# First raw-Bass version of a graph-attention block plus top-2 mixture-of-experts FFN, software-pipelined over 16 token blocks with hand-placed semaphores

A Trainium2 kernel in raw Bass, reviewed for correctness before it was run.

## The reference

~~~python
import numpy as np
import jax
import jax.numpy as jnp
def _softmax(x, axis=-1):
    return jax.nn.softmax(x, axis=axis)
def _gelu(x):
    return jax.nn.gelu(x, approximate=True)
def _silu(x):
    return jax.nn.silu(x)
def _sigmoid(x):
    return jax.nn.sigmoid(x)
def _layernorm(x, axis=-1, eps=1e-05):
    m = jnp.mean(x, axis=axis, keepdims=True)
    v = jnp.var(x, axis=axis, keepdims=True)
    return (x - m) / jnp.sqrt(v + eps)
def _scatter_add(tgt, idx, src, axis=0):
    return tgt.at[idx].add(src)
def _segment_sum(src, seg, n):
    return jax.ops.segment_sum(src, seg, n)
kernel_name = 'mk_adj_ffn_d1_adj_r2_36823b'
def setup_inputs(seed: int=0):
    np.random.seed(seed)
    _w = jnp.asarray
    def _rec_inputs():
        import jax
        import jax.numpy as jnp
        _gk = jax.random.key(seed)
        x = -0.0002928 + 1 * jax.random.normal(jax.random.fold_in(_gk, 1), (128, 64, 128), jnp.float32)
        _a = jax.random.bernoulli(jax.random.fold_in(_gk, 2), 0.125, (64, 64))
        _a = jnp.logical_or(_a, jnp.swapaxes(_a, -1, -2))
        _a = jnp.logical_or(_a, jnp.eye(64, dtype=bool))
        adj = _a.astype(jnp.int32)
        return (x, adj)
    x, adj = _rec_inputs()
    def _L0_gnn_setup():
        import jax, jax.numpy as jnp
        import numpy as np
        ALPHA = 0.2
        NEG_INF = -1000000000000.0
        key = jax.random.key(seed)
        k1, k2, k3, k4, k5 = jax.random.split(key, 5)
        B, N, C_in, C_out = (8, 1024, 128, 128)
        inp = jax.random.normal(k1, (B, N, C_in), dtype=jnp.float32)
        adj = jax.random.randint(k2, (N, N), 0, 2, dtype=jnp.int32)
        limit = 1.414 * np.sqrt(6.0 / (C_in + C_out))
        W1 = jax.random.uniform(k3, (C_in, C_out), jnp.float32, -limit, limit)
        W2 = jax.random.uniform(k4, (C_in, C_out), jnp.float32, -limit, limit)
        W3 = jax.random.uniform(k5, (C_in, C_out), jnp.float32, -limit, limit)
        return {'inp': inp, 'adj': adj, 'W1': W1, 'W2': W2, 'W3': W3}
    _L0_gnn_all = _L0_gnn_setup()
    _L0_gnn_in = {k: v for k, v in _L0_gnn_all.items() if k in ('W1', 'W2', 'W3')}
    del _L0_gnn_all
    def _L0_ffn_setup():
        import jax, jax.numpy as jnp
        import numpy as np
        N_EXPERTS = 8
        TOP_K = 2
        key = jax.random.key(seed)
        ks = jax.random.split(key, 5)
        B, T, C, E, H = (8, 1024, 128, 8, 341)
        scale = 1.0 / np.sqrt(C)
        return {'x': jax.random.normal(ks[0], (B, T, C), dtype=jnp.float32), 'router_w': jax.random.normal(ks[1], (E, C), dtype=jnp.float32) * scale, 'w1': jax.random.normal(ks[2], (E, H, C), dtype=jnp.float32) * scale, 'w2': jax.random.normal(ks[3], (E, C, H), dtype=jnp.float32) * (1.0 / np.sqrt(H)), 'w3': jax.random.normal(ks[4], (E, H, C), dtype=jnp.float32) * scale}
    _L0_ffn_all = _L0_ffn_setup()
    _L0_ffn_in = {k: v for k, v in _L0_ffn_all.items() if k in ('router_w', 'w1', 'w2', 'w3')}
    del _L0_ffn_all
    return {'x': x, 'adj': adj, 'L0_gnn_W1': _L0_gnn_in['W1'], 'L0_gnn_W2': _L0_gnn_in['W2'], 'L0_gnn_W3': _L0_gnn_in['W3'], 'L0_ffn_router_w': _L0_ffn_in['router_w'], 'L0_ffn_w1': _L0_ffn_in['w1'], 'L0_ffn_w2': _L0_ffn_in['w2'], 'L0_ffn_w3': _L0_ffn_in['w3']}
def reference(x, adj, L0_gnn_W1, L0_gnn_W2, L0_gnn_W3, L0_ffn_router_w, L0_ffn_w1, L0_ffn_w2, L0_ffn_w3):
    import jax
    import jax.numpy as jnp
    def _L0_gnn_ref(inp, adj, W1, W2, W3):
        import jax, jax.numpy as jnp
        import numpy as np
        ALPHA = 0.2
        NEG_INF = -1000000000000.0
        h1 = jnp.einsum('bnc,cd->bnd', inp, W1)
        h2 = jnp.einsum('bnc,cd->bnd', inp, W2)
        h3 = jnp.einsum('bnc,cd->bnd', inp, W3)
        e = jnp.einsum('bnd,bmd->bnm', h1, h2)
        e = jax.nn.leaky_relu(e, ALPHA)
        e = jnp.where(adj[None, :, :] > 0, e, NEG_INF)
        attention = jax.nn.softmax(e, axis=-1)
        h_prime = jnp.einsum('bnm,bmd->bnd', attention, h3)
        return jax.nn.relu(h_prime)
    def _L0_ffn_ref(x, router_w, w1, w2, w3):
        import jax, jax.numpy as jnp
        import numpy as np
        N_EXPERTS = 8
        TOP_K = 2
        B, T, C = x.shape
        flat = x.reshape(-1, C)
        logits = flat @ router_w.T
        probs = jax.nn.softmax(logits, axis=-1)
        topk_probs, topk_idx = jax.lax.top_k(probs, TOP_K)
        topk_probs = topk_probs / (jnp.sum(topk_probs, axis=-1, keepdims=True) + 1e-09)
        onehot = jax.nn.one_hot(topk_idx, N_EXPERTS, dtype=flat.dtype)
        gates = jnp.einsum('nk,nke->ne', topk_probs, onehot)
        h1 = jnp.einsum('nc,ehc->neh', flat, w1)
        h3 = jnp.einsum('nc,ehc->neh', flat, w3)
        h = jax.nn.silu(h1) * h3
        y = jnp.einsum('neh,ech->nec', h, w2)
        out = jnp.einsum('ne,nec->nc', gates, y)
        return out.reshape(B, T, C)
    x = x + _L0_gnn_ref(_layernorm(x, axis=-1), adj, L0_gnn_W1, L0_gnn_W2, L0_gnn_W3)
    x = x + _L0_ffn_ref(_layernorm(x, axis=-1), L0_ffn_router_w, L0_ffn_w1, L0_ffn_w2, L0_ffn_w3)
    return x
_drawn_inputs = setup_inputs
def setup_inputs(seed=0):
    import zlib
    import numpy as np
    out = dict(_drawn_inputs(seed))
    spreads = {}
    factors = {}
    for name, (base, spread) in spreads.items():
        noise = np.random.default_rng([zlib.crc32(name.encode()), seed]).standard_normal(out[name].shape)
        drawn = base * np.exp(spread * noise) if base else spread * noise
        out[name] = jnp.asarray(drawn.astype(out[name].dtype))
    for name, factor in factors.items():
        out[name] = (out[name] * factor).astype(out[name].dtype)
    return out
~~~

## The kernel

A first version; none has passed the check yet.

The kernel runs layernorm, masked graph attention, a second layernorm, top-2 routing and an eight-expert FFN over 16 blocks of 512 tokens. All five engines run hand-written programs. The FFN of block b overlaps the routing of block b+1 and the attention of block b+2, with even and odd blocks alternating between paired buffers. Large products use fp32r operands split into a coarse and a fine part, so three fast matmuls come close to fp32 accuracy. The hidden units are packed into 22 chunks of 128, and gates are spread over partitions through a small DRAM scratch.

~~~python
from contextlib import ExitStack
import concourse.bass as bass
from concourse import mybir
BATCH, N, C = 128, 64, 128
E, H = 8, 341
P = 128
T = BATCH * N
BT = 512
NB = T // BT
TI = BT // P
FULL = H // P
REST = H - FULL * P
PURE = E * FULL
MIXED = -(-E * REST // P)
CH = PURE + MIXED
LAG = 3
ALPHA, NEG, EPS, TOP_EPS = 0.2, 1e12, 1e-5, 1e-9
SEGMENTS = []
for _k in range(MIXED):
    _p = 0
    while _p < P:
        _e = min((_k * P + _p) // REST, E - 1)
        _end = P if _e == E - 1 else min(P, (_e + 1) * REST - _k * P)
        SEGMENTS.append((_k, _p, _end, _e))
        _p = _end
GATE_DMAS = 1 + len(SEGMENTS)
FIRST_HALF = 9
def kernel_body(nc, x, adj, gnn_w1T, gnn_w2T, gnn_w3, routerT, w1T, w3T, w2, outT):
    fp32, fp32r, i32 = mybir.dt.float32, mybir.dt.float32r, mybir.dt.int32
    ALU, ACT, X = mybir.AluOpType, mybir.ActivationFunctionType, mybir.AxisListType.X
    PE, DVE, SCA, POOL, SP = nc.tensor, nc.vector, nc.scalar, nc.gpsimd, nc.sync
    x_blocks = x.rearrange("(b t p) c -> p b t c", t=TI, p=P)
    gate_rows = [nc.dram_tensor(f"gate_rows{i}", (E, BT), fp32).ap() for i in range(2)]
    with ExitStack() as ctx:
        def sb(name, shape, dt=fp32):
            return ctx.enter_context(nc.sbuf_tensor(name, shape, dt))
        def pair(name, shape, dt=fp32, n=2):
            return [sb(f"{name}{i}", shape, dt) for i in range(n)]
        def bank(name):
            return ctx.enter_context(nc.psum_tensor(name, [P, BT], fp32))
        def sem(name):
            return ctx.enter_context(nc.semaphore(name))
        ident = sb("ident", [P, P])
        adj_sb = sb("adj_sb", [P, N], i32)
        mask = sb("mask", [P, TI, N])
        no_edge = sb("no_edge", [P, TI, N])
        earlier = sb("earlier", [P, TI, E, E])
        minus_half = sb("minus_half", [P, TI])
        g1T, g2T, g3 = sb("g1T", [P, C]), sb("g2T", [P, C]), sb("g3", [P, C])
        scores_w = sb("scores_w", [P, C])
        rw = sb("rw", [P, P])
        rw_hi, rw_lo = sb("rw_hi", [P, P], fp32r), sb("rw_lo", [P, P], fp32r)
        w1_hi, w1_lo = sb("w1_hi", [P, CH, P], fp32r), sb("w1_lo", [P, CH, P], fp32r)
        w3_hi, w3_lo = sb("w3_hi", [P, CH, P], fp32r), sb("w3_lo", [P, CH, P], fp32r)
        w2_hi, w2_lo = sb("w2_hi", [P, CH, P], fp32r), sb("w2_lo", [P, CH, P], fp32r)
        gate = pair("gate", [P, E + MIXED, BT])
        w1_in = gate[1][:, 0:6, :].rearrange("p a b -> p (a b)")[:, 0:CH * P].rearrange("p (c k) -> p c k", k=P)
        w3_in = gate[1][:, 6:12, :].rearrange("p a b -> p (a b)")[:, 0:CH * P].rearrange("p (c k) -> p c k", k=P)
        w2_in = gate[0][:, 0:6, :].rearrange("p a b -> p (a b)")[:, 0:CH * P].rearrange("p (c k) -> p c k", k=P)
        x_in = pair("x_in", [P, TI, C])
        stats = sb("stats", [P, TI, 6])
        mean_var = sb("mean_var", [P, TI, 2])
        var_eps = sb("var_eps", [P, TI])
        rstd = sb("rstd", [P, TI])
        xn = sb("xn", [P, TI, C])
        xnT = sb("xnT", [P, BT])
        qT = sb("qT", [P, BT])
        v = sb("v", [P, TI, C])
        small_e = sb("small_e", [P, TI, N])
        scores = sb("scores", [P, TI, N])
        row_max = sb("row_max", [P, TI])
        probs = sb("probs", [P, TI, P])
        row_sum = sb("row_sum", [P, TI])
        row_scale = sb("row_scale", [P, TI])
        probsT = sb("probsT", [P, TI, P])
        att = sb("att", [P, TI, C])
        x2 = pair("x2", [P, TI, C])
        xT_hi, xT_lo = pair("xT_hi", [P, BT], fp32r), pair("xT_lo", [P, BT], fp32r)
        logitsT = sb("logitsT", [E, BT])
        logits = sb("logits", [P, TI, E])
        top = sb("top", [P, TI])
        shifted = sb("shifted", [P, TI, E])
        expo = sb("expo", [P, TI, E])
        total = sb("total", [P, TI])
        prob = sb("prob", [P, TI, E])
        above = sb("above", [P, TI, E, E])
        tied = sb("tied", [P, TI, E, E])
        rank = sb("rank", [P, TI, E])
        gates = sb("gates", [P, TI, E])
        gatesT = sb("gatesT", [TI * E, P])
        act = pair("act", [P, BT])
        gated = pair("gated", [P, BT])
        hid = pair("hid", [P, BT])
        hid_hi, hid_lo = pair("hid_hi", [P, BT], fp32r, 4), pair("hid_lo", [P, BT], fp32r, 4)
        y_out = sb("y_out", [P, BT])
        h1_ps, h3_ps = [bank("h1_ps0"), bank("h1_ps1")], [bank("h3_ps0"), bank("h3_ps1")]
        y_ps = bank("y_ps")
        A, B = bank("att_ps0"), bank("att_ps1")
        gnn_in, adj_in, x_arrived = sem("gnn_in"), sem("adj_in"), sem("x_arrived")
        w1_arrived, w3_arrived, w2_arrived = sem("w1_arrived"), sem("w3_arrived"), sem("w2_arrived")
        pool_step, dve_step, sum_step = sem("pool_step"), sem("dve_step"), sem("sum_step")
        ident_set, consts_set, masks_set = sem("ident_set"), sem("consts_set"), sem("masks_set")
        wprod_ps, wprod_set = sem("wprod_ps"), sem("wprod_set")
        hi_split, lo_split_dve, lo_split_pool = sem("hi_split"), sem("lo_split_dve"), sem("lo_split_pool")
        moments1, rstd1, xn_set, xT_ps, xT_set = (sem(n) for n in ("moments1", "rstd1", "xn_set", "xT_ps", "xT_set"))
        q_ps, q_set, v_ps, v_set, e_ps = (sem(n) for n in ("q_ps", "q_set", "v_ps", "v_set", "e_ps"))
        small_set, leaky_set, masked_set, shifted_set = (sem(n) for n in ("small_set", "leaky_set", "masked_set", "shifted_set"))
        probs_set, scale_set, pT_ps, pT_set, pv_ps = (sem(n) for n in ("probs_set", "scale_set", "pT_ps", "pT_set", "pv_ps"))
        att_set, x2_set, moments2, rstd2, xn2_set = (sem(n) for n in ("att_set", "x2_set", "moments2", "rstd2", "xn2_set"))
        x2T_ps, xhi_set, xlo_set, lgT_ps, lgT_set = (sem(n) for n in ("x2T_ps", "xhi_set", "xlo_set", "lgT_ps", "lgT_set"))
        lg_ps, lg_shifted, lg_exp, gates_set, gT_ps = (sem(n) for n in ("lg_ps", "lg_shifted", "lg_exp", "gates_set", "gT_ps"))
        gT_set, rows_written, gate_loaded, lg_set = (sem(n) for n in ("gT_set", "rows_written", "gate_loaded", "lg_set"))
        h1_done, h3_done, act_set, gated_set = (sem(n) for n in ("h1_done", "h3_done", "act_set", "gated_set"))
        hid_set, hhi_set, hlo_set, w2_done = (sem(n) for n in ("hid_set", "hhi_set", "hlo_set", "w2_done"))
        y_set, out_stored = sem("y_set"), sem("out_stored")
        block = ctx.enter_context(nc.Block())
        def wait(eng, s, count):
            if not isinstance(count, int) or count > 0:
                eng.wait_ge(s, count)
        def over_blocks(eng, start, body):
            start()
            body(0, 0, True, True)
            with eng.Fori(0, (NB - 4) // 2) as i:
                body(i * 2 + 1, 1, True, True)
                body(i * 2 + 2, 0, True, True)
            body(NB - 3, 1, True, True)
            body(NB - 2, 0, True, False)
            body(NB - 1, 1, False, False)
        @block.sync
        def _(sp):
            def load_x(n, par):
                wait(sp, x2_set, n - 1)
                sp.dma_start(x_in[par][:], x_blocks[:, bass.ds(n, 1)].rearrange("p b t c -> p (b t) c")
                             if not isinstance(n, int) else x_blocks[:, n]).then_inc(x_arrived, 16)
            def load_gates(n, par):
                wait(sp, gate_loaded, (n - 1) * (16 * GATE_DMAS))
                sp.wait_ge(gT_set, n + 1)
                sp.dma_start(gate_rows[par].rearrange("e (t p) -> t e p", t=TI), gatesT[:]).then_inc(rows_written, 16)
                sp.wait_ge(rows_written, n * 16 + 16)
                wait(sp, gated_set, (n - 1) * CH)
                sp.dma_start(gate[par][:, 0:E, :].rearrange("p e t -> p (e t)"),
                             gate_rows[par].rearrange("e t -> (e t)").partition_broadcast(P)).then_inc(gate_loaded, 16)
                for k, p0, p1, e in SEGMENTS:
                    sp.dma_start(gate[par][p0:p1, E + k, :],
                                 gate_rows[par][e].partition_broadcast(p1 - p0)).then_inc(gate_loaded, 16)
            def store_out(n):
                sp.wait_ge(y_set, n + 1)
                sp.dma_start(outT[:, bass.ds(n * BT, BT)], y_out[:]).then_inc(out_stored, 16)
            def start():
                load_x(0, 0)
                sp.dma_start(g1T[:], gnn_w1T).then_inc(gnn_in, 16)
                sp.dma_start(g2T[:], gnn_w2T).then_inc(gnn_in, 16)
                sp.dma_start(g3[:], gnn_w3).then_inc(gnn_in, 16)
                sp.dma_start(rw[:], routerT).then_inc(gnn_in, 16)
                sp.dma_start(adj_sb[0:N, :], adj).then_inc(adj_in, 16)
                sp.dma_start(adj_sb[N:P, :], adj).then_inc(adj_in, 16)
                load_x(1, 1)
                sp.dma_start(w1_in, w1T.rearrange("c (k h) -> c k h", h=P)).then_inc(w1_arrived, 16)
                sp.dma_start(w3_in, w3T.rearrange("c (k h) -> c k h", h=P)).then_inc(w3_arrived, 16)
                sp.dma_start(w2_in, w2.rearrange("(k h) c -> h k c", h=P)).then_inc(w2_arrived, 16)
                sp.wait_ge(hi_split, 4)
                sp.wait_ge(lo_split_dve, 1)
                sp.wait_ge(lo_split_pool, 2)
                load_gates(0, 0)
            def body(b, par, second, first):
                if first:
                    load_x(b + 2, par)
                if not isinstance(b, int) or b > 0:
                    store_out(b - 1)
                if second:
                    load_gates(b + 1, 1 - par)
            over_blocks(sp, start, body)
            store_out(NB - 1)
            sp.wait_ge(out_stored, NB * 16)
        @block.tensor
        def _(pe):
            def split_product(out, hi_w, lo_w, hi_x, lo_x, start=True, stop=True):
                PE.matmul(out, hi_w, hi_x, start=start, stop=False, skip_group_check=True)
                PE.matmul(out, hi_w, lo_x, start=False, stop=False, skip_group_check=True)
                return PE.matmul(out, lo_w, hi_x, start=False, stop=stop, skip_group_check=True)
            def first_half(n, par, c):
                if c == 2:
                    pe.wait_ge(xn_set, n + 1)
                    wait(pe, lg_set, n)
                    for t in range(TI):
                        last = PE.transpose(A[:, t * P:(t + 1) * P], xn[:, t, :], ident[:])
                    last.then_inc(xT_ps, 1)
                if c == 4:
                    pe.wait_ge(xT_set, n + 1)
                    wait(pe, gT_set, n)
                    PE.matmul(B[:], scores_w[:], xnT[:], start=True, stop=True).then_inc(q_ps, 1)
                    for t in range(TI):
                        last = PE.matmul(A[:, t * P:(t + 1) * P], xnT[:, t * P:(t + 1) * P], g3[:],
                                         start=True, stop=True, skip_group_check=True)
                    last.then_inc(v_ps, 1)
                if c == 6:
                    pe.wait_ge(q_set, n + 1)
                    for t in range(TI):
                        for g in range(2):
                            at = t * P + g * N
                            last = PE.matmul(B[g * N:(g + 1) * N, t * N:(t + 1) * N], qT[:, at:at + N],
                                             xnT[:, at:at + N], start=True, stop=True, skip_group_check=True)
                    last.then_inc(e_ps, 1)
                if c == 10:
                    pe.wait_ge(probs_set, n + 1)
                    pe.wait_ge(v_set, n + 1)
                    for t in range(TI):
                        last = PE.transpose(A[:, t * P:(t + 1) * P], probs[:, t, :], ident[:])
                    last.then_inc(pT_ps, 1)
                if c == 12:
                    pe.wait_ge(pT_set, n + 1)
                    for t in range(TI):
                        last = PE.matmul(B[:, t * P:(t + 1) * P], probsT[:, t, :], v[:, t, :],
                                         start=True, stop=True, skip_group_check=True)
                    last.then_inc(pv_ps, 1)
            def second_half(n, par, c):
                if c == 2:
                    pe.wait_ge(xn2_set, n + 1)
                    for t in range(TI):
                        last = PE.transpose(A[:, t * P:(t + 1) * P], xn[:, t, :], ident[:])
                    last.then_inc(x2T_ps, 1)
                if c == 4:
                    pe.wait_ge(xlo_set, n + 1)
                    pe.wait_ge(att_set, n + 1)
                    split_product(B[:], rw_hi[:], rw_lo[:], xT_hi[par][:], xT_lo[par][:]).then_inc(lgT_ps, 1)
                if c == 5:
                    pe.wait_ge(lgT_set, n + 1)
                    for t in range(TI):
                        last = PE.transpose(A[:, t * E:(t + 1) * E], logitsT[:, t * P:(t + 1) * P],
                                            ident[0:E, 0:E])
                    last.then_inc(lg_ps, 1)
                if c == 8:
                    pe.wait_ge(gates_set, n + 1)
                    PE.transpose(B[0:TI * E, 0:P], gates[:].rearrange("p t e -> p (t e)"),
                                 ident[:]).then_inc(gT_ps, 1)
            def start():
                pe.wait_ge(gnn_in, 64)
                PE.matmul(B[:, 0:C], g1T[:], g2T[:], start=True, stop=True).then_inc(wprod_ps, 1)
                pe.wait_ge(ident_set, 1)
                pe.wait_ge(wprod_set, 1)
                for c in range(CH):
                    first_half(0, 0, c)
                for c in range(CH):
                    second_half(0, 0, c)
                for c in range(CH):
                    first_half(1, 1, c)
            def body(b, par, second, first):
                pe.wait_ge(xlo_set, b + 1)
                for c in range(CH):
                    g, i = b * CH + c, (par * CH + c)
                    if isinstance(b, int) and b == 0 and c == 0:
                        pe.wait_ge(lo_split_dve, 1)
                        pe.wait_ge(lo_split_pool, 1)
                    wait(pe, act_set, g - 1)
                    split_product(h1_ps[i % 2][:], w1_hi[:, c, :], w1_lo[:, c, :],
                                  xT_hi[par][:], xT_lo[par][:]).then_inc(h1_done, 1)
                    wait(pe, gated_set, g - 1)
                    split_product(h3_ps[i % 2][:], w3_hi[:, c, :], w3_lo[:, c, :],
                                  xT_hi[par][:], xT_lo[par][:]).then_inc(h3_done, 1)
                    if c >= LAG:
                        pe.wait_ge(hlo_set, g - LAG + 1)
                        if c == LAG:
                            if isinstance(b, int) and b == 0:
                                pe.wait_ge(lo_split_pool, 2)
                            wait(pe, y_set, b)
                        split_product(y_ps[:], w2_hi[:, c - LAG, :], w2_lo[:, c - LAG, :],
                                      hid_hi[(i - LAG) % 4][:], hid_lo[(i - LAG) % 4][:],
                                      start=(c == LAG), stop=False).then_inc(w2_done, 1)
                        if c == LAG:
                            for t in range(TI):
                                PE.matmul(y_ps[:, t * P:(t + 1) * P], x2[par][:, t, :], ident[:],
                                          start=False, stop=False, skip_group_check=True)
                    elif not isinstance(b, int) or b > 0:
                        tail_product(b, par, c)
                    if second:
                        second_half(b + 1, 1 - par, c)
                    if first and c >= FIRST_HALF:
                        first_half(b + 2, par, c - FIRST_HALF)
            def tail_product(b, par, c):
                g, i = b * CH + c - LAG, (par * CH + c - LAG) % 4
                k = CH - LAG + c
                pe.wait_ge(hlo_set, g + 1)
                split_product(y_ps[:], w2_hi[:, k, :], w2_lo[:, k, :], hid_hi[i][:], hid_lo[i][:],
                              start=False, stop=(k == CH - 1)).then_inc(w2_done, 1)
            over_blocks(pe, start, body)
            for c in range(LAG):
                tail_product(NB, 0, c)
        @block.scalar
        def _(sc):
            def first_half(n, par, c):
                if c == 3:
                    sc.wait_ge(xT_ps, n + 1)
                    SCA.activation(xnT[:], A[:], ACT.Copy).then_inc(xT_set, 1)
                if c == 5:
                    sc.wait_ge(v_ps, n + 1)
                    SCA.activation(v[:].rearrange("p t c -> p (t c)"), A[:], ACT.Copy).then_inc(v_set, 1)
                if c == 7:
                    sc.wait_ge(e_ps, n + 1)
                    SCA.activation(small_e[:].rearrange("p t c -> p (t c)"), B[:, 0:TI * N], ACT.Copy,
                                   scale=ALPHA).then_inc(small_set, 1)
                if c == 9:
                    sc.wait_ge(shifted_set, n + 1)
                    for g in range(2):
                        at = slice(g * N, (g + 1) * N)
                        last = SCA.activation(probs[at, :, at], scores[at, :, :], ACT.Exp)
                    last.then_inc(probs_set, 1)
                if c == 12:
                    sc.wait_ge(pv_ps, n + 1)
                    sc.wait_ge(scale_set, n + 1)
                    for t in range(TI):
                        last = SCA.activation(att[:, t, :], B[:, t * P:(t + 1) * P], ACT.Relu,
                                              scale=row_scale[:, t:t + 1])
                    last.then_inc(att_set, 1)
            def second_half(n, par, c):
                if c == 3:
                    sc.wait_ge(x2T_ps, n + 1)
                    SCA.activation(xT_hi[par][:], A[:], ACT.Copy).then_inc(xhi_set, 1)
                if c == 6:
                    sc.wait_ge(lg_shifted, n + 1)
                    SCA.activation(expo[:].rearrange("p t e -> p (t e)"),
                                   shifted[:].rearrange("p t e -> p (t e)"), ACT.Exp).then_inc(lg_exp, 1)
            def coarse(g, i):
                sc.wait_ge(hid_set, g + 1)
                wait(sc, w2_done, g - 3)
                SCA.activation(hid_hi[i % 4][:], hid[i % 2][:], ACT.Copy).then_inc(hhi_set, 1)
            def start():
                sc.wait_ge(wprod_ps, 1)
                SCA.activation(scores_w[:], B[:, 0:C], ACT.Copy).then_inc(wprod_set, 1)
                SCA.activation(rw_hi[:], rw[:], ACT.Copy).then_inc(hi_split, 1)
                sc.wait_ge(w1_arrived, 16)
                SCA.activation(w1_hi[:], w1_in, ACT.Copy).then_inc(hi_split, 1)
                for c in range(CH):
                    first_half(0, 0, c)
                    if c == 8:
                        sc.wait_ge(w3_arrived, 16)
                        SCA.activation(w3_hi[:], w3_in, ACT.Copy).then_inc(hi_split, 1)
                    if c == 10:
                        sc.wait_ge(w2_arrived, 16)
                        SCA.activation(w2_hi[:], w2_in, ACT.Copy).then_inc(hi_split, 1)
                for c in range(CH):
                    second_half(0, 0, c)
                for c in range(CH):
                    first_half(1, 1, c)
            def body(b, par, second, first):
                for c in range(CH):
                    g, i = b * CH + c, par * CH + c
                    sc.wait_ge(h1_done, g + 1)
                    wait(sc, hid_set, g - 1)
                    SCA.activation(act[i % 2][:], h1_ps[i % 2][:], ACT.Silu).then_inc(act_set, 1)
                    if not isinstance(g, int) or g > 0:
                        coarse(g - 1, i - 1)
                    if c == LAG and (not isinstance(b, int) or b > 0):
                        result(b - 1)
                    if second:
                        second_half(b + 1, 1 - par, c)
                    if first and c >= FIRST_HALF:
                        first_half(b + 2, par, c - FIRST_HALF)
            def result(n):
                sc.wait_ge(w2_done, n * CH + CH)
                wait(sc, out_stored, n * 16)
                SCA.activation(y_out[:], y_ps[:], ACT.Copy).then_inc(y_set, 1)
            over_blocks(sc, start, body)
            coarse(NB * CH - 1, 2 * CH - 1)
            result(NB - 1)
        @block.vector
        def _(dve):
            done = [0]
            STEPS1, STEPS2 = 2, 13
            STEPS = STEPS1 + STEPS2
            def step(instruction, base):
                done[0] += 1
                instruction.then_inc(dve_step, 1)
                dve.wait_ge(dve_step, base + done[0])
            def first_half(n, par, c):
                base = n * STEPS + 2
                if c == 0:
                    done[0] = 0
                    dve.wait_ge(x_arrived, n * 16 + 16)
                    wait(dve, rstd2, n)
                    for t in range(TI):
                        last = DVE.bn_stats(stats[:, t, :], x_in[par][:, t, :])
                    step(last, base)
                    for t in range(TI):
                        last = DVE.bn_aggr(mean_var[:, t, :], stats[:, t, :])
                    last.then_inc(moments1, 1)
                if c == 1:
                    dve.wait_ge(rstd1, n + 1)
                    wait(dve, x2T_ps, n)
                    for t in range(TI):
                        last = DVE.tensor_scalar(xn[:, t, :], x_in[par][:, t, :], mean_var[:, t, 0:1],
                                                 rstd[:, t:t + 1], ALU.subtract, ALU.mult)
                    last.then_inc(xn_set, 1)
                if c == 5:
                    dve.wait_ge(q_ps, n + 1)
                    DVE.tensor_copy(qT[:], B[:]).then_inc(q_set, 1)
                if c == 7:
                    dve.wait_ge(small_set, n + 1)
                    DVE.tensor_tensor(scores[:].rearrange("p t m -> p (t m)"), B[:, 0:TI * N],
                                      small_e[:].rearrange("p t m -> p (t m)"), ALU.max).then_inc(leaky_set, 1)
                if c == 8:
                    dve.wait_ge(masked_set, n + 1)
                    step(DVE.reduce_max(row_max[:], scores[:], axis=X), base)
                    DVE.tensor_tensor(scores[:], scores[:], row_max[:].unsqueeze(2).broadcast_to([P, TI, N]),
                                      ALU.subtract).then_inc(shifted_set, 1)
                if c == 10:
                    dve.wait_ge(probs_set, n + 1)
                    step2(DVE.reduce_sum(row_sum[:], probs[:], axis=X), n)
                    DVE.reciprocal(row_scale[:], row_sum[:]).then_inc(scale_set, 1)
                if c == 11:
                    dve.wait_ge(pT_ps, n + 1)
                    DVE.tensor_copy(probsT[:].rearrange("p t m -> p (t m)"), A[:]).then_inc(pT_set, 1)
            def step2(instruction, n):
                instruction.then_inc(sum_step, 1)
                dve.wait_ge(sum_step, n + 1)
            def second_half(n, par, c):
                base = n * STEPS + 2 + STEPS1
                if c == 0:
                    done[0] = 0
                    dve.wait_ge(x2_set, n + 1)
                    for t in range(TI):
                        last = DVE.bn_stats(stats[:, t, :], x2[par][:, t, :])
                    step(last, base)
                    for t in range(TI):
                        last = DVE.bn_aggr(mean_var[:, t, :], stats[:, t, :])
                    last.then_inc(moments2, 1)
                if c == 1:
                    dve.wait_ge(rstd2, n + 1)
                    for t in range(TI):
                        last = DVE.tensor_scalar(xn[:, t, :], x2[par][:, t, :], mean_var[:, t, 0:1],
                                                 rstd[:, t:t + 1], ALU.subtract, ALU.mult)
                    last.then_inc(xn2_set, 1)
                if c == 3:
                    dve.wait_ge(xhi_set, n + 1)
                    DVE.tensor_tensor(xT_lo[par][:], A[:], xT_hi[par][:].bitcast(fp32),
                                      ALU.subtract).then_inc(xlo_set, 1)
                if c == 5:
                    dve.wait_ge(lgT_ps, n + 1)
                    DVE.tensor_copy(logitsT[:], B[0:E, :]).then_inc(lgT_set, 1)
                if c == 6:
                    dve.wait_ge(lg_ps, n + 1)
                    ins = DVE.tensor_copy(logits[:].rearrange("p t e -> p (t e)"), A[:, 0:TI * E])
                    ins.then_inc(lg_set, 1)
                    dve.wait_ge(lg_set, n + 1)
                    step(DVE.reduce_max(top[:], logits[:], axis=X), base)
                    DVE.tensor_tensor(shifted[:], logits[:], top[:].unsqueeze(2).broadcast_to([P, TI, E]),
                                      ALU.subtract).then_inc(lg_shifted, 1)
                if c == 7:
                    dve.wait_ge(lg_exp, n + 1)
                    per_token = lambda a: a[:].unsqueeze(2).broadcast_to([P, TI, E])
                    this = prob[:].unsqueeze(3).broadcast_to([P, TI, E, E])
                    other = prob[:].unsqueeze(2).broadcast_to([P, TI, E, E])
                    step(DVE.reduce_sum(total[:], expo[:], axis=X), base)
                    step(DVE.reciprocal(top[:], total[:]), base)
                    step(DVE.tensor_tensor(prob[:], expo[:], per_token(top), ALU.mult), base)
                    DVE.tensor_tensor(above[:], other, this, ALU.is_gt)
                    step(DVE.tensor_tensor(tied[:], other, this, ALU.is_equal), base)
                    step(DVE.tensor_tensor(tied[:], tied[:], earlier[:], ALU.mult), base)
                    step(DVE.tensor_tensor(above[:], above[:], tied[:], ALU.add), base)
                    step(DVE.reduce_sum(rank[:], above[:], axis=X), base)
                    step(DVE.scalar_tensor_tensor(gates[:], rank[:], 1.5, prob[:], ALU.is_lt, ALU.mult), base)
                    step(DVE.reduce_sum(total[:], gates[:], axis=X), base)
                    step(DVE.tensor_scalar_add(total[:], total[:], TOP_EPS), base)
                    step(DVE.reciprocal(top[:], total[:]), base)
                    DVE.tensor_tensor(gates[:], gates[:], per_token(top), ALU.mult).then_inc(gates_set, 1)
                if c == 9:
                    dve.wait_ge(gT_ps, n + 1)
                    wait(dve, rows_written, n * 16)
                    DVE.tensor_copy(gatesT[:], B[0:TI * E, 0:P]).then_inc(gT_set, 1)
            def fine(g, i):
                dve.wait_ge(hhi_set, g + 1)
                DVE.tensor_tensor(hid_lo[i % 4][:], hid[i % 2][:], hid_hi[i % 4][:].bitcast(fp32),
                                  ALU.subtract).then_inc(hlo_set, 1)
            def start():
                done[0] = 0
                dve.wait_ge(adj_in, 32)
                edges = adj_sb[:].unsqueeze(1).broadcast_to([P, TI, N])
                step(DVE.tensor_scalar(mask[:], edges, 0.0, None, ALU.is_gt), 0)
                step(DVE.tensor_scalar(no_edge[:], mask[:], -1.0, NEG, ALU.add, ALU.mult), 0)
                DVE.memset(probs[:], 0.0).then_inc(masks_set, 1)
                for c in range(CH):
                    if c == 2:
                        dve.wait_ge(hi_split, 2)
                        DVE.tensor_tensor(rw_lo[:], rw[:], rw_hi[:].bitcast(fp32), ALU.subtract)
                        DVE.tensor_tensor(w1_lo[:], w1_in, w1_hi[:].bitcast(fp32),
                                          ALU.subtract).then_inc(lo_split_dve, 1)
                    first_half(0, 0, c)
                dve.wait_ge(consts_set, 1)
                for c in range(CH):
                    second_half(0, 0, c)
                for c in range(CH):
                    first_half(1, 1, c)
            def body(b, par, second, first):
                dve.wait_ge(gate_loaded, (b + 1) * (16 * GATE_DMAS))
                for c in range(CH):
                    g, i = b * CH + c, par * CH + c
                    weight = c // FULL if c < PURE else E + c - PURE
                    dve.wait_ge(h3_done, g + 1)
                    wait(dve, hid_set, g - 1)
                    DVE.tensor_tensor(gated[i % 2][:], h3_ps[i % 2][:], gate[par][:, weight, :],
                                      ALU.mult).then_inc(gated_set, 1)
                    if not isinstance(g, int) or g > 0:
                        fine(g - 1, i - 1)
                    if second:
                        second_half(b + 1, 1 - par, c)
                    if first and c >= FIRST_HALF:
                        first_half(b + 2, par, c - FIRST_HALF)
            over_blocks(dve, start, body)
            fine(NB * CH - 1, 2 * CH - 1)
        @block.gpsimd
        def _(pool):
            def reciprocal_root(n, k, signal):
                POOL.tensor_scalar(var_eps[:], mean_var[:, :, 1], EPS, None, ALU.add).then_inc(pool_step, 1)
                pool.wait_ge(pool_step, n * 3 + k)
                POOL.tensor_tensor(rstd[:], var_eps[:], minus_half[:], ALU.pow).then_inc(signal, 1)
            def first_half(n, par, c):
                if c == 0:
                    pool.wait_ge(moments1, n + 1)
                    wait(pool, xn2_set, n)
                    reciprocal_root(n, 1 + 3, rstd1)
                if c == 7:
                    pool.wait_ge(leaky_set, n + 1)
                    POOL.tensor_tensor(scores[:], scores[:], mask[:], ALU.mult).then_inc(pool_step, 1)
                    pool.wait_ge(pool_step, n * 3 + 2 + 3)
                    POOL.tensor_tensor(scores[:], scores[:], no_edge[:], ALU.add).then_inc(masked_set, 1)
                if c == 12:
                    pool.wait_ge(att_set, n + 1)
                    wait(pool, w2_done, (n - 1) * CH)
                    POOL.tensor_tensor(x2[par][:], x_in[par][:], att[:], ALU.add).then_inc(x2_set, 1)
            def second_half(n, par, c):
                if c == 0:
                    pool.wait_ge(moments2, n + 1)
                    reciprocal_root(n, 3 + 3, rstd2)
            def start():
                POOL.memset(ident[:], 0.0).then_inc(pool_step, 1)
                pool.wait_ge(pool_step, 1)
                POOL.affine_select(out=ident[:], in_=ident[:], compare_op=ALU.not_equal, fill=1.0, base=0,
                                   pattern=[[-1, P]], channel_multiplier=1).then_inc(ident_set, 1)
                POOL.memset(earlier[:], 1.0).then_inc(pool_step, 1)
                pool.wait_ge(pool_step, 2)
                POOL.affine_select(out=earlier[:], in_=earlier[:], compare_op=ALU.is_gt, fill=0.0, base=0,
                                   pattern=[[0, TI], [1, E], [-1, E]], channel_multiplier=0).then_inc(consts_set, 1)
                POOL.memset(minus_half[:], -0.5).then_inc(pool_step, 1)
                pool.wait_ge(pool_step, 3)
                pool.wait_ge(masks_set, 1)
                for c in range(CH):
                    first_half(0, 0, c)
                pool.wait_ge(hi_split, 3)
                POOL.tensor_tensor(w3_lo[:], w3_in, w3_hi[:].bitcast(fp32), ALU.subtract).then_inc(lo_split_pool, 1)
                for c in range(CH):
                    second_half(0, 0, c)
                pool.wait_ge(hi_split, 4)
                POOL.tensor_tensor(w2_lo[:], w2_in, w2_hi[:].bitcast(fp32), ALU.subtract).then_inc(lo_split_pool, 1)
                for c in range(CH):
                    first_half(1, 1, c)
            def body(b, par, second, first):
                for c in range(CH):
                    g, i = b * CH + c, par * CH + c
                    pool.wait_ge(act_set, g + 1)
                    pool.wait_ge(gated_set, g + 1)
                    wait(pool, hlo_set, g - 1)
                    POOL.tensor_tensor(hid[i % 2][:], act[i % 2][:], gated[i % 2][:], ALU.mult).then_inc(hid_set, 1)
                    if second:
                        second_half(b + 1, 1 - par, c)
                    if first and c >= FIRST_HALF:
                        first_half(b + 2, par, c - FIRST_HALF)
            over_blocks(pool, start, body)
def hidden_order():
    whole = [e * H + k for e in range(E) for k in range(FULL * P)]
    rest = [e * H + FULL * P + k for e in range(E) for k in range(REST)]
    return whole + rest
def kernel(x, adj, L0_gnn_W1, L0_gnn_W2, L0_gnn_W3, L0_ffn_router_w, L0_ffn_w1, L0_ffn_w2, L0_ffn_w3):
    import numpy as np
    import concourse.bacc as bacc
    from concourse.bass_utils import run_bass_kernel_spmd
    def a(v):
        return np.asarray(v)
    order = hidden_order()
    pad = CH * P - len(order)
    router = np.pad(a(L0_ffn_router_w).T, ((0, 0), (0, P - E)))
    w1T = np.pad(a(L0_ffn_w1).reshape(E * H, C)[order].T, ((0, 0), (0, pad)))
    w3T = np.pad(a(L0_ffn_w3).reshape(E * H, C)[order].T, ((0, 0), (0, pad)))
    w2 = np.pad(a(L0_ffn_w2).transpose(0, 2, 1).reshape(E * H, C)[order], ((0, pad), (0, 0)))
    given = {
        "x_dram": a(x).reshape(T, C), "adj_dram": a(adj), "gnn_w1T_dram": a(L0_gnn_W1).T,
        "gnn_w2T_dram": a(L0_gnn_W2).T, "gnn_w3_dram": a(L0_gnn_W3), "router_dram": router,
        "w1T_dram": w1T, "w3T_dram": w3T, "w2_dram": w2,
    }
    given = {k: np.ascontiguousarray(v) for k, v in given.items()}
    nc = bacc.Bacc("TRN2", target_bir_lowering=False, num_devices=1)
    args = [nc.dram_tensor(k, v.shape, mybir.dt.from_np(v.dtype), kind="ExternalInput").ap()
            for k, v in given.items()]
    args.append(nc.dram_tensor("outT_dram", (C, T), mybir.dt.float32, kind="ExternalOutput").ap())
    kernel_body(nc, *args)
    got = run_bass_kernel_spmd(nc, [given], core_ids=[0]).results[0]["outT_dram"]
    return np.ascontiguousarray(got.T).reshape(BATCH, N, C)
~~~

## The check

The check is the build for the chip, then a run in the instruction-level simulator with its race detector on. The run must end, and the outputs must be finite and agree with the reference within bounds. The ways it can end:

A. it passes
B. a data race: two accesses to the same memory (SBUF, PSUM or DRAM) that nothing orders, a PSUM bank conflict among them
C. a semaphore race: a wait that different increments can meet, or an increment or clear that is not ordered with a wait and can change what the wait sees
D. deadlock or hang: instructions wait on each other for ever, whether the build finds the cycle, the simulator stops, or the run times out
E. NaN or inf turns up in an output or on the way
F. wrong values: finite, but they differ from the reference by more than the check allows
G. a read of memory that was never written or still holds another tile's data, or an access out of bounds
H. the build refuses the kernel: no space, an operand or instruction that the hardware rules do not allow, or a check of the builder such as low-precision accumulation
I. the chip stops the program with an error

## The review, before the run

**Space.** SBUF sums to about 201,500 bytes per partition, under the roughly 208 KiB that is usable. PSUM uses 7 of 8 banks. There are 65 semaphores.

**Step counters, safe.**
- DVE takes 2 steps at the start, then 2 per first half and 13 per second half. This matches `STEPS1, STEPS2 = 2, 13`; the row sum uses `sum_step` instead.
- Pool uses 3 at the start and 3 per block, which matches `n * 3 + k`.

**Banks A and B, safe.** Each hand-over has a wait.
- For A these are `xT_set`, `v_set`, `pT_set`, `xlo_set` and `lg_set`.
- For B these are `wprod_set` at the start, then `q_set`, `pT_set` (after `leaky_set`), `att_set`, `gates_set` and `gT_set`.
- Where ACT and DVE both read one bank, DVE waits for `small_set` or `xhi_set`.

**FFN rings, safe.** 22 ≡ 2 mod 4, so `i = par * CH + c` gives the right slot in the four-deep `hid_hi`/`hid_lo`, also at `i - 1 = -1`. Reuse is held by `w2_done >= g - 3`, `hlo_set >= g - 1` and `hid_set >= g - 1`.

**y_ps, safe.** The bank starts at c = 3 and receives 19 products in its own block plus 3 tail products in the next. `result` waits for `n * CH + CH`.

**Deadlock.** The tight place is Pool's `wait(pool, w2_done, (n - 1) * CH)` at chunk 21 of body b.
- It needs the three tail products that PE issues in body b+1.
- Those need `fine` of chunk 21, which DVE runs before it blocks on `x2_set`.
- They also need only `act` and `gated` of chunk 0 of block b+1, so the cycle does not close.

**Gates, safe.**
- There are 13 segments, so `GATE_DMAS` is 14, and the segments cover all 128 partitions of each mixed chunk.
- DVE waits for the full 224 per block.
- Block n's loads follow `gT_set >= n + 1`, which DVE raises after its wait on block n−1's loads. Two blocks' increments therefore never mix.
- The weights staged in `gate` are released by `hi_split`, `lo_split_dve` and `lo_split_pool`.

**Numerics, safe.** The product W1·W2ᵀ, the block-diagonal softmax, tie-breaking by `earlier`, zero padding and the hi/lo split all agree with the reference.

**Least trusted: `x_arrived`.** SP's `start` issues `load_x(0, 0)` and later `load_x(1, 1)`.
- For n = 1, `wait(sp, x2_set, n - 1)` asks for 0 and is skipped. SP waits on nothing between the two loads.
- Both loads are therefore in flight and both add 16 to `x_arrived`.
- DVE's first wait is `dve.wait_ge(x_arrived, n * 16 + 16)`, which is 16 for n = 0. `bn_stats` then reads `x_in[0]`.
- The Trainium skill's DMA page says that up to 16 engines each post their own increment, and that DMAs sharing a queue are not completion-ordered. Two in-flight DMAs on one semaphore can thus pass such a wait early.

The steady state has the same gap. `load_x(n + 1)` waits for `x2_set >= n`, which says nothing about load n having landed. The preceding `gT_set` wait is met by DVE just before DVE waits for load n. The weight loads avoid this with `w1_arrived`, `w3_arrived` and `w2_arrived`. `gnn_in` and `adj_in` avoid it by waiting for their totals. Of these semaphores, only `x_arrived` waits for a partial count while another load is outstanding. A semaphore per parity would close most of it.

**Build doubts.**
- `gate_rows[par].rearrange("e (t p) -> t e p", t=TI)` is [4, 8, 128] against `gatesT[:]` at [32, 128]. A builder that demands equal shapes would refuse it.
- `ALU.pow` in a Pool `tensor_tensor` and fp32r outputs from Pool are smaller doubts.

If the detector treats one queue's DMAs as ordered, the kernel has a fair chance of passing.

A 22%, B 7%, C 47%, D 4%, E 2%, F 3%, G 2%, H 12%, I 1%

Forecast: C

## The result

The version failed with a semaphore race.

~~~text
SemaphoreRace: SP (I-118) increments semaphore 102:x_arrived from 48 to 64 and is not ordered after DVE (I-3568)'s wait for it >= 48, which can be met by SP (I-84) (incremented it to 48) and also by this update: on hardware the wait may pass after either.
~~~

## The repair

A later version passed the same check. Against the failing version:

~~~diff
--- before.py
+++ after.py
@@ -45,7 +45,7 @@
         mask = sb("mask", [P, TI, N])
         no_edge = sb("no_edge", [P, TI, N])
         earlier = sb("earlier", [P, TI, E, E])
-        minus_half = sb("minus_half", [P, TI])
+        minus_half, eps = sb("minus_half", [P, TI]), sb("eps", [P, TI])
         g1T, g2T, g3 = sb("g1T", [P, C]), sb("g2T", [P, C]), sb("g3", [P, C])
         scores_w = sb("scores_w", [P, C])
         rw = sb("rw", [P, P])
@@ -59,7 +59,7 @@
         w2_in = gate[0][:, 0:6, :].rearrange("p a b -> p (a b)")[:, 0:CH * P].rearrange("p (c k) -> p c k", k=P)
         x_in = pair("x_in", [P, TI, C])
         stats = sb("stats", [P, TI, 6])
-        mean_var = sb("mean_var", [P, TI, 2])
+        mean, apart, squares = sb("mean", [P, TI]), sb("apart", [P, TI]), sb("squares", [P, TI])
         var_eps = sb("var_eps", [P, TI])
         rstd = sb("rstd", [P, TI])
         xn = sb("xn", [P, TI, C])
@@ -76,7 +76,7 @@
         att = sb("att", [P, TI, C])
         x2 = pair("x2", [P, TI, C])
         xT_hi, xT_lo = pair("xT_hi", [P, BT], fp32r), pair("xT_lo", [P, BT], fp32r)
-        logitsT = sb("logitsT", [E, BT])
+        logitsT = sb("logitsT", [P, BT])
         logits = sb("logits", [P, TI, E])
         top = sb("top", [P, TI])
         shifted = sb("shifted", [P, TI, E])
@@ -130,14 +130,14 @@
         def _(sp):
             def load_x(n, par):
                 wait(sp, x2_set, n - 1)
+                wait(sp, xn_set, n)
                 sp.dma_start(x_in[par][:], x_blocks[:, bass.ds(n, 1)].rearrange("p b t c -> p (b t) c")
                              if not isinstance(n, int) else x_blocks[:, n]).then_inc(x_arrived, 16)
             def load_gates(n, par):
-                wait(sp, gate_loaded, (n - 1) * (16 * GATE_DMAS))
+                wait(sp, gated_set, (n - 1) * CH)
                 sp.wait_ge(gT_set, n + 1)
                 sp.dma_start(gate_rows[par].rearrange("e (t p) -> t e p", t=TI), gatesT[:]).then_inc(rows_written, 16)
                 sp.wait_ge(rows_written, n * 16 + 16)
-                wait(sp, gated_set, (n - 1) * CH)
                 sp.dma_start(gate[par][:, 0:E, :].rearrange("p e t -> p (e t)"),
                              gate_rows[par].rearrange("e t -> (e t)").partition_broadcast(P)).then_inc(gate_loaded, 16)
                 for k, p0, p1, e in SEGMENTS:
@@ -154,10 +154,10 @@
                 sp.dma_start(rw[:], routerT).then_inc(gnn_in, 16)
                 sp.dma_start(adj_sb[0:N, :], adj).then_inc(adj_in, 16)
                 sp.dma_start(adj_sb[N:P, :], adj).then_inc(adj_in, 16)
-                load_x(1, 1)
                 sp.dma_start(w1_in, w1T.rearrange("c (k h) -> c k h", h=P)).then_inc(w1_arrived, 16)
                 sp.dma_start(w3_in, w3T.rearrange("c (k h) -> c k h", h=P)).then_inc(w3_arrived, 16)
                 sp.dma_start(w2_in, w2.rearrange("(k h) c -> h k c", h=P)).then_inc(w2_arrived, 16)
+                load_x(1, 1)
                 sp.wait_ge(hi_split, 4)
                 sp.wait_ge(lo_split_dve, 1)
                 sp.wait_ge(lo_split_pool, 2)
@@ -226,8 +226,7 @@
                 if c == 5:
                     pe.wait_ge(lgT_set, n + 1)
                     for t in range(TI):
-                        last = PE.transpose(A[:, t * E:(t + 1) * E], logitsT[:, t * P:(t + 1) * P],
-                                            ident[0:E, 0:E])
+                        last = PE.transpose(A[:, t * P:(t + 1) * P], logitsT[:, t * P:(t + 1) * P], ident[:])
                     last.then_inc(lg_ps, 1)
                 if c == 8:
                     pe.wait_ge(gates_set, n + 1)
@@ -365,29 +364,35 @@
         @block.vector
         def _(dve):
             done = [0]
-            STEPS1, STEPS2 = 2, 13
+            STEPS1, STEPS2 = 5, 16
             STEPS = STEPS1 + STEPS2
             def step(instruction, base):
                 done[0] += 1
                 instruction.then_inc(dve_step, 1)
                 dve.wait_ge(dve_step, base + done[0])
+            def moments(source, base, signal):
+                for t in range(TI):
+                    last = DVE.bn_stats(stats[:, t, :], source[:, t, :])
+                step(last, base)
+                DVE.tensor_tensor(mean[:], stats[:, :, 1], stats[:, :, 4], ALU.add)
+                DVE.tensor_tensor(apart[:], stats[:, :, 1], stats[:, :, 4], ALU.subtract)
+                step(DVE.tensor_tensor(squares[:], stats[:, :, 2], stats[:, :, 5], ALU.add), base)
+                DVE.tensor_scalar(mean[:], mean[:], 0.5, None, ALU.mult)
+                step(DVE.tensor_tensor(apart[:], apart[:], apart[:], ALU.mult), base)
+                step(DVE.scalar_tensor_tensor(squares[:], apart[:], C / 4, squares[:], ALU.mult, ALU.add), base)
+                DVE.tensor_scalar(var_eps[:], squares[:], 1 / C, EPS, ALU.mult, ALU.add).then_inc(signal, 1)
             def first_half(n, par, c):
                 base = n * STEPS + 2
                 if c == 0:
                     done[0] = 0
                     dve.wait_ge(x_arrived, n * 16 + 16)
                     wait(dve, rstd2, n)
-                    for t in range(TI):
-                        last = DVE.bn_stats(stats[:, t, :], x_in[par][:, t, :])
-                    step(last, base)
-                    for t in range(TI):
-                        last = DVE.bn_aggr(mean_var[:, t, :], stats[:, t, :])
-                    last.then_inc(moments1, 1)
+                    moments(x_in[par], base, moments1)
                 if c == 1:
                     dve.wait_ge(rstd1, n + 1)
                     wait(dve, x2T_ps, n)
                     for t in range(TI):
-                        last = DVE.tensor_scalar(xn[:, t, :], x_in[par][:, t, :], mean_var[:, t, 0:1],
+                        last = DVE.tensor_scalar(xn[:, t, :], x_in[par][:, t, :], mean[:, t:t + 1],
                                                  rstd[:, t:t + 1], ALU.subtract, ALU.mult)
                     last.then_inc(xn_set, 1)
                 if c == 5:
@@ -417,16 +422,11 @@
                 if c == 0:
                     done[0] = 0
                     dve.wait_ge(x2_set, n + 1)
-                    for t in range(TI):
-                        last = DVE.bn_stats(stats[:, t, :], x2[par][:, t, :])
-                    step(last, base)
-                    for t in range(TI):
-                        last = DVE.bn_aggr(mean_var[:, t, :], stats[:, t, :])
-                    last.then_inc(moments2, 1)
+                    moments(x2[par], base, moments2)
                 if c == 1:
                     dve.wait_ge(rstd2, n + 1)
                     for t in range(TI):
-                        last = DVE.tensor_scalar(xn[:, t, :], x2[par][:, t, :], mean_var[:, t, 0:1],
+                        last = DVE.tensor_scalar(xn[:, t, :], x2[par][:, t, :], mean[:, t:t + 1],
                                                  rstd[:, t:t + 1], ALU.subtract, ALU.mult)
                     last.then_inc(xn2_set, 1)
                 if c == 3:
@@ -435,10 +435,10 @@
                                       ALU.subtract).then_inc(xlo_set, 1)
                 if c == 5:
                     dve.wait_ge(lgT_ps, n + 1)
-                    DVE.tensor_copy(logitsT[:], B[0:E, :]).then_inc(lgT_set, 1)
+                    DVE.tensor_copy(logitsT[:], B[:]).then_inc(lgT_set, 1)
                 if c == 6:
                     dve.wait_ge(lg_ps, n + 1)
-                    ins = DVE.tensor_copy(logits[:].rearrange("p t e -> p (t e)"), A[:, 0:TI * E])
+                    ins = DVE.tensor_copy(logits[:], A[:].rearrange("p (t e) -> p t e", t=TI)[:, :, 0:E])
                     ins.then_inc(lg_set, 1)
                     dve.wait_ge(lg_set, n + 1)
                     step(DVE.reduce_max(top[:], logits[:], axis=X), base)
@@ -508,19 +508,17 @@
             fine(NB * CH - 1, 2 * CH - 1)
         @block.gpsimd
         def _(pool):
-            def reciprocal_root(n, k, signal):
-                POOL.tensor_scalar(var_eps[:], mean_var[:, :, 1], EPS, None, ALU.add).then_inc(pool_step, 1)
-                pool.wait_ge(pool_step, n * 3 + k)
+            def reciprocal_root(signal):
                 POOL.tensor_tensor(rstd[:], var_eps[:], minus_half[:], ALU.pow).then_inc(signal, 1)
             def first_half(n, par, c):
                 if c == 0:
                     pool.wait_ge(moments1, n + 1)
                     wait(pool, xn2_set, n)
-                    reciprocal_root(n, 1 + 3, rstd1)
+                    reciprocal_root(rstd1)
                 if c == 7:
                     pool.wait_ge(leaky_set, n + 1)
                     POOL.tensor_tensor(scores[:], scores[:], mask[:], ALU.mult).then_inc(pool_step, 1)
-                    pool.wait_ge(pool_step, n * 3 + 2 + 3)
+                    pool.wait_ge(pool_step, n + 4)
                     POOL.tensor_tensor(scores[:], scores[:], no_edge[:], ALU.add).then_inc(masked_set, 1)
                 if c == 12:
                     pool.wait_ge(att_set, n + 1)
@@ -529,7 +527,7 @@
             def second_half(n, par, c):
                 if c == 0:
                     pool.wait_ge(moments2, n + 1)
-                    reciprocal_root(n, 3 + 3, rstd2)
+                    reciprocal_root(rstd2)
             def start():
                 POOL.memset(ident[:], 0.0).then_inc(pool_step, 1)
                 pool.wait_ge(pool_step, 1)
~~~

## Which parts matter

Each of these was run through the same check:

- only the part of the repair at lines 133 to 140 (from `sp.dma_start(x_in[par][:], x_blocks[:, bass.ds(n, 1)].rearrange("p b t`) of the failing version: passed the check
- only the part of the repair at lines 157 to 368 (from `load_x(1, 1)`) of the failing version: was refused by the build ("AssertionError: matmul contraction dimension (K) mismatch: lhsT has 8, rhs has 128 /   line 284, in _: over_blocks(pe, start, body) /   line 121, in over_blocks: start()")
- only the part of the repair at lines 511 to 532 (from `def reciprocal_root(n, k, signal):`) of the failing version: read memory that it had not written, or went out of bounds ("RuntimeError: Attempt to read data for sbuf tensor var_eps (id: 31) accessed memory that's uninitialized")

## Why

**The fault.** All loads of `x` count on one semaphore, `x_arrived`. The consumer waits for a partial total, `dve.wait_ge(x_arrived, n * 16 + 16)`. The only wait inside `load_x` is `wait(sp, x2_set, n - 1)`, which says nothing about whether DVE has passed its wait for load n−1.

**Counting to the message.**
- SP issues load 0 and load 1 in `start`, then load 2 in `body(0)`. These take the semaphore to 16, 32 and 48.
- Load 3 is the 48 to 64 increment. `body(1)` issues it, the first body call of the loop's first trip.
- DVE's wait for 48 belongs to `first_half(2, 0, 0)`. It runs in `body(0)` at c = 9, since `FIRST_HALF = 9`.
- Just before that wait, in the same chunk, `second_half(1, 1, 9)` raises `gT_set` to 2.

The waits SP passes between load 2 and load 3 are `gT_set >= 2`, `rows_written >= 32` and `x2_set >= 2`. The first is raised in DVE's code just before the wait for 48. The second is SP's own DMA. The third is Pool's add for block 1. None of them comes after DVE's wait, so load 3 may be in flight while DVE still waits for load 2. Increments of either load can then make up the 48, which is what the tool says.

**What removes it.** The part at lines 133 to 140 passed the check alone. In it, `load_x` gains `wait(sp, xn_set, n)`. DVE raises `xn_set` for block n−1 at c == 1, after its wait for load n−1 at c == 0. Load 3 therefore needs `xn_set >= 3`, which cannot hold before the wait for 48 has passed. Only one `x` load can be outstanding, so this is a cure and not a silencing.

The same part also changes `load_gates`: `wait(sp, gate_loaded, (n - 1) * (16 * GATE_DMAS))` goes, and the `gated_set` wait moves up in its place. The old wait ran after SP had issued block n−1's gate loads, so their increments are not ordered after it. They could not make it pass early, because its count was already reached before they were issued: `load_gates(n - 1)` waits for `gT_set >= n`, which DVE raises after waiting for that same total. SP first reaches that wait with a positive count in `load_gates(2)`, after load 3. It cannot be behind the printed message.

**What is unrelated.**
- Lines 157 to 368 alone were refused by the build. They use the full `ident[:]`, while `logitsT` is widened in another part.
- Lines 511 to 532 alone read `var_eps` unwritten, because its new writer, `moments`, is in another part.
- These failures come from splitting the repair. The new layernorm moments, the wider logits transpose and the later place of `load_x(1, 1)` are not needed to clear the race.

**Not settled.** By the code, load 1 is not ordered after the wait for 16, nor load 2 after the wait for 32, but before these waits DVE has waited for `adj_in` and, through `hi_split`, for `w1_arrived`, whose loads SP issued after loads 0 and 1 respectively. The message names neither. No run isolates the `xn_set` line from the `load_gates` change, so whether the old `gate_loaded` wait would have been reported next is open. The single line `wait(sp, xn_set, n)` is the smallest fix the code supports, not run alone.

## On a chip

It could do harm: the Trainium skill's DMA page says each participating DMA engine posts its own increment, and reports a trn2 test in which two in-flight DMAs on one semaphore let a wait pass with partitions still stale. Here `bn_stats` would then read part of an old `x_in` tile. By the code, load 2 is issued well ahead of load 3, so the window at the reported place looks narrow; no chip run is shown.

## The review in hindsight

The review chose C and named `x_arrived` as the place that deserves the least trust. The deciding step was to ask what SP has waited for before the next load, and to answer "The preceding `gT_set` wait is met by DVE just before DVE waits for load n." That is the ordering gap behind the tool's 48 to 64 message.

It led with the start-up pair, loads 0 and 1, and gave the steady state second. The tool reported the steady-state pair.

"Gates, safe" checked DVE's waits on `gate_loaded` but did not mention SP's own `wait(sp, gate_loaded, (n - 1) * (16 * GATE_DMAS))`, which runs while the previous block's gate loads may be in flight. The conclusion "Two blocks' increments therefore never mix" still holds by the code, since block n−1's loads are issued only after DVE has seen the full total of the earlier blocks. The passing part replaces that SP wait, and no run shows whether the detector would have reported it.

"A semaphore per parity would close most of it" was too cautious. Load n+2 waits for `x2_set >= n + 1`, which follows DVE's wait for load n, so by the code it would close the gap fully (not run).

The doubt over the shape of the `gate_rows` transfer is answered: that line is unchanged in the passing version.

## What to carry to other kernels

When several DMAs share one semaphore and a consumer waits for a running count, find what makes the issuer hold the next DMA until that consumer has passed its wait for the previous one, or until the previous one is known to have landed. A wait that frees the destination buffer, like `x2_set` here, is a different guarantee. A signal the consumer raises before the wait does not help; look for one raised after it, like `xn_set`, and check that the issuer waits for the count that belongs to the previous load. Semaphores that are waited on only at their full total, like `gnn_in` and `adj_in`, do not have this problem.
